# Moving the Pool engine's share of the attention stage's layer norm (squares, power, scaling) to a later pipeline trip

A Trainium2 kernel in raw Bass, reviewed for correctness before it was run.

## The reference

~~~python
import numpy as np
import jax
import jax.numpy as jnp
def _softmax(x, axis=-1):
    return jax.nn.softmax(x, axis=axis)
def _gelu(x):
    return jax.nn.gelu(x, approximate=True)
def _silu(x):
    return jax.nn.silu(x)
def _sigmoid(x):
    return jax.nn.sigmoid(x)
def _layernorm(x, axis=-1, eps=1e-05):
    m = jnp.mean(x, axis=axis, keepdims=True)
    v = jnp.var(x, axis=axis, keepdims=True)
    return (x - m) / jnp.sqrt(v + eps)
def _scatter_add(tgt, idx, src, axis=0):
    return tgt.at[idx].add(src)
def _segment_sum(src, seg, n):
    return jax.ops.segment_sum(src, seg, n)
kernel_name = 'mk_vit_tower_d1_tok_img256_r4_30f2f9'
def setup_inputs(seed: int=0):
    np.random.seed(seed)
    _w = jnp.asarray
    def _rec_inputs():
        import jax
        import jax.numpy as jnp
        _rk = jax.random.key(seed)
        x = -0.000125008 + 0.999885 * jax.random.normal(jax.random.fold_in(_rk, 1), (4, 64, 64, 64), jnp.float32)
        return x
    x = _rec_inputs()
    def _L0_tok_setup():
        import jax, jax.numpy as jnp
        import numpy as np
        DIM = 64
        NH = 8
        WH, WW = (8, 8)
        def _rope_axis(x, axis):
            half = x.shape[-1]
            inv_freq = 1.0 / 10000.0 ** (jnp.arange(0, half, 2, dtype=jnp.float32) / half)
            pos = jnp.arange(x.shape[axis], dtype=jnp.float32)
            ang = pos[:, None] * inv_freq
            cos, sin = (jnp.cos(ang), jnp.sin(ang))
            shape = [1, 1, 1, ang.shape[-1]]
            shape[axis] = ang.shape[0]
            cos = cos.reshape(shape).astype(x.dtype)
            sin = sin.reshape(shape).astype(x.dtype)
            x1, x2 = (x[..., 0::2], x[..., 1::2])
            r1 = x1 * cos - x2 * sin
            r2 = x1 * sin + x2 * cos
            return jnp.stack([r1, r2], axis=-1).reshape(x.shape)
        def _rope2(x):
            half = x.shape[-1] // 2
            return jnp.concatenate([_rope_axis(x[..., :half], 1), _rope_axis(x[..., half:], 2)], axis=-1)
        key = jax.random.key(seed)
        ks = jax.random.split(key, 5)
        B, H, W, C = (32, 64, 64, DIM)
        s = 1.0 / np.sqrt(C)
        return {'x': jax.random.normal(ks[0], (B, H, W, C), dtype=jnp.float32), 'qkv_w': jax.random.uniform(ks[1], (3 * C, C), jnp.float32, -s, s), 'qkv_b': jax.random.uniform(ks[2], (3 * C,), jnp.float32, -s, s), 'proj_w': jax.random.uniform(ks[3], (C, C), jnp.float32, -s, s), 'proj_b': jax.random.uniform(ks[4], (C,), jnp.float32, -s, s)}
    _L0_tok_all = _L0_tok_setup()
    _L0_tok_in = {k: v for k, v in _L0_tok_all.items() if k in ('qkv_w', 'qkv_b', 'proj_w', 'proj_b')}
    del _L0_tok_all
    def _L0_attn_setup():
        import jax, jax.numpy as jnp
        import numpy as np
        B, L, DIN, DT_RANK, N = (4, 512, 64, 16, 16)
        def _selective_scan(u, delta, A, Bm, Cm, D):
            deltaA = jnp.einsum('bld,dn->bldn', delta, A)
            deltaBu = jnp.einsum('bld,bld,bln->bldn', delta, u, Bm)
            shifted = jnp.concatenate([deltaA[:, 1:], jnp.zeros_like(deltaA[:, :1])], axis=1)
            cum = jnp.exp(jnp.flip(jnp.cumsum(jnp.flip(shifted, axis=1), axis=1), axis=1))
            x = deltaBu * cum
            x = jnp.cumsum(x, axis=1) / (cum + 1e-12)
            out = jnp.einsum('bldn,bln->bld', x, Cm)
            return out + u * D
        key = jax.random.key(seed)
        k0, k1, k2 = jax.random.split(key, 3)
        inputs = jax.random.normal(k0, (B, L, DIN), dtype=jnp.float32)
        W_dbc = jax.random.normal(k1, (DIN, DT_RANK + 2 * N), dtype=jnp.float32) * 0.05
        W_dt = jax.random.normal(k2, (DT_RANK, DIN), dtype=jnp.float32) * 0.05
        b_dt = jnp.zeros((DIN,), dtype=jnp.float32)
        A_log = jnp.log(jnp.tile(jnp.arange(1, N + 1, dtype=jnp.float32)[None, :], (DIN, 1)))
        D = jnp.ones((DIN,), dtype=jnp.float32)
        return {'inputs': inputs, 'W_dbc': W_dbc, 'W_dt': W_dt, 'b_dt': b_dt, 'A_log': A_log, 'D': D}
    _L0_attn_all = _L0_attn_setup()
    _L0_attn_in = {k: v for k, v in _L0_attn_all.items() if k in ('W_dbc', 'W_dt', 'b_dt', 'A_log', 'D')}
    del _L0_attn_all
    def _L0_ffn_setup():
        import jax, jax.numpy as jnp
        import numpy as np
        B, K, D = (128, 16, 64)
        E = 32
        H = int(D * 0.25)
        key = jax.random.key(seed)
        ks = jax.random.split(key, 7)
        d_rs = D ** (-0.5)
        h_rs = H ** (-0.5)
        x = jax.random.normal(ks[0], (B, K, D), dtype=jnp.float32)
        router_w = jax.random.uniform(ks[1], (E, D), jnp.float32, -d_rs, d_rs)
        router_b = jax.random.uniform(ks[2], (E,), jnp.float32, -d_rs, d_rs)
        W1 = jax.random.uniform(ks[3], (E, D, H), jnp.float32, -h_rs, h_rs)
        b1 = jax.random.uniform(ks[4], (E, H), jnp.float32, -h_rs, h_rs)
        W2 = jax.random.uniform(ks[5], (E, H, D), jnp.float32, -d_rs, d_rs)
        b2 = jax.random.uniform(ks[6], (E, D), jnp.float32, -d_rs, d_rs)
        return {'x': x, 'router_w': router_w, 'router_b': router_b, 'W1': W1, 'b1': b1, 'W2': W2, 'b2': b2}
    _L0_ffn_all = _L0_ffn_setup()
    _L0_ffn_in = {k: v for k, v in _L0_ffn_all.items() if k in ('router_w', 'router_b', 'W1', 'b1', 'W2', 'b2')}
    del _L0_ffn_all
    return {'x': x, 'L0_tok_qkv_w': _L0_tok_in['qkv_w'], 'L0_tok_qkv_b': _L0_tok_in['qkv_b'], 'L0_tok_proj_w': _L0_tok_in['proj_w'], 'L0_tok_proj_b': _L0_tok_in['proj_b'], 'L0_attn_W_dbc': _L0_attn_in['W_dbc'], 'L0_attn_W_dt': _L0_attn_in['W_dt'], 'L0_attn_b_dt': _L0_attn_in['b_dt'], 'L0_attn_A_log': _L0_attn_in['A_log'], 'L0_attn_D': _L0_attn_in['D'], 'L0_ffn_router_w': _L0_ffn_in['router_w'], 'L0_ffn_router_b': _L0_ffn_in['router_b'], 'L0_ffn_W1': _L0_ffn_in['W1'], 'L0_ffn_b1': _L0_ffn_in['b1'], 'L0_ffn_W2': _L0_ffn_in['W2'], 'L0_ffn_b2': _L0_ffn_in['b2']}
def reference(x, L0_tok_qkv_w, L0_tok_qkv_b, L0_tok_proj_w, L0_tok_proj_b, L0_attn_W_dbc, L0_attn_W_dt, L0_attn_b_dt, L0_attn_A_log, L0_attn_D, L0_ffn_router_w, L0_ffn_router_b, L0_ffn_W1, L0_ffn_b1, L0_ffn_W2, L0_ffn_b2):
    import jax
    import jax.numpy as jnp
    def _L0_tok_ref(x, qkv_w, qkv_b, proj_w, proj_b):
        import jax, jax.numpy as jnp
        import numpy as np
        DIM = 64
        NH = 8
        WH, WW = (8, 8)
        def _rope_axis(x, axis):
            half = x.shape[-1]
            inv_freq = 1.0 / 10000.0 ** (jnp.arange(0, half, 2, dtype=jnp.float32) / half)
            pos = jnp.arange(x.shape[axis], dtype=jnp.float32)
            ang = pos[:, None] * inv_freq
            cos, sin = (jnp.cos(ang), jnp.sin(ang))
            shape = [1, 1, 1, ang.shape[-1]]
            shape[axis] = ang.shape[0]
            cos = cos.reshape(shape).astype(x.dtype)
            sin = sin.reshape(shape).astype(x.dtype)
            x1, x2 = (x[..., 0::2], x[..., 1::2])
            r1 = x1 * cos - x2 * sin
            r2 = x1 * sin + x2 * cos
            return jnp.stack([r1, r2], axis=-1).reshape(x.shape)
        def _rope2(x):
            half = x.shape[-1] // 2
            return jnp.concatenate([_rope_axis(x[..., :half], 1), _rope_axis(x[..., half:], 2)], axis=-1)
        B, H, W, C = x.shape
        hd = C // NH
        N = WH * WW
        xw = x.reshape(B, H // WH, WH, W // WW, WW, C).transpose(0, 1, 3, 2, 4, 5).reshape(-1, N, C)
        qkv = xw @ qkv_w.T + qkv_b
        qkv = qkv.reshape(-1, N, 3, NH, hd).transpose(2, 0, 3, 1, 4)
        q, k, v = (qkv[0], qkv[1], qkv[2])
        q = _rope2(q.reshape(-1, WH, WW, hd)).reshape(-1, NH, N, hd)
        k = _rope2(k.reshape(-1, WH, WW, hd)).reshape(-1, NH, N, hd)
        scale = hd ** (-0.5)
        attn = jax.nn.softmax(q * scale @ jnp.swapaxes(k, -2, -1), axis=-1)
        out = (attn @ v).transpose(0, 2, 1, 3).reshape(-1, N, C)
        out = out.reshape(B, H // WH, W // WW, WH, WW, C).transpose(0, 1, 3, 2, 4, 5).reshape(B, H * W, C)
        return out @ proj_w.T + proj_b
    def _L0_attn_ref(inputs, W_dbc, W_dt, b_dt, A_log, D):
        import jax, jax.numpy as jnp
        import numpy as np
        B, L, DIN, DT_RANK, N = (4, 512, 64, 16, 16)
        def _selective_scan(u, delta, A, Bm, Cm, D):
            deltaA = jnp.einsum('bld,dn->bldn', delta, A)
            deltaBu = jnp.einsum('bld,bld,bln->bldn', delta, u, Bm)
            shifted = jnp.concatenate([deltaA[:, 1:], jnp.zeros_like(deltaA[:, :1])], axis=1)
            cum = jnp.exp(jnp.flip(jnp.cumsum(jnp.flip(shifted, axis=1), axis=1), axis=1))
            x = deltaBu * cum
            x = jnp.cumsum(x, axis=1) / (cum + 1e-12)
            out = jnp.einsum('bldn,bln->bld', x, Cm)
            return out + u * D
        A = -jnp.exp(A_log)
        deltaBC = inputs @ W_dbc
        delta, Bm, Cm = jnp.split(deltaBC, [DT_RANK, DT_RANK + N], axis=-1)
        delta = jax.nn.softplus(delta @ W_dt + b_dt)
        return _selective_scan(inputs, delta, A, Bm, Cm, D)
    def _L0_ffn_ref(x, router_w, router_b, W1, b1, W2, b2):
        import jax, jax.numpy as jnp
        import numpy as np
        B, K, D = (128, 16, 64)
        E = 32
        H = int(D * 0.25)
        xf = x.reshape(-1, D)
        logits = xf @ router_w.T + router_b
        idx = jnp.argmax(logits, axis=-1)
        w1t = jnp.take(W1, idx, axis=0)
        h = jnp.einsum('nd,ndh->nh', xf, w1t) + jnp.take(b1, idx, axis=0)
        h = jax.nn.relu(h)
        w2t = jnp.take(W2, idx, axis=0)
        out = jnp.einsum('nh,nhd->nd', h, w2t) + jnp.take(b2, idx, axis=0)
        out = jax.nn.relu(out)
        return out.reshape(x.shape)
    h = _L0_tok_ref(x, L0_tok_qkv_w, L0_tok_qkv_b, L0_tok_proj_w, L0_tok_proj_b)
    h = h + _L0_attn_ref(_layernorm(h, axis=-1), L0_attn_W_dbc, L0_attn_W_dt, L0_attn_b_dt, L0_attn_A_log, L0_attn_D)
    h = h + _L0_ffn_ref(_layernorm(h, axis=-1), L0_ffn_router_w, L0_ffn_router_b, L0_ffn_W1, L0_ffn_b1, L0_ffn_W2, L0_ffn_b2)
    return h
_drawn_inputs = setup_inputs
def setup_inputs(seed=0):
    import zlib
    import numpy as np
    out = dict(_drawn_inputs(seed))
    spreads = {'L0_attn_b_dt': (0.0, 0.8), 'L0_attn_D': (1.0, 0.2)}
    factors = {'L0_attn_W_dbc': 2.701, 'L0_attn_W_dt': 8.0, 'L0_attn_A_log': 5.462, 'L0_ffn_b1': 3.674}
    for name, (base, spread) in spreads.items():
        noise = np.random.default_rng([zlib.crc32(name.encode()), seed]).standard_normal(out[name].shape)
        drawn = base * np.exp(spread * noise) if base else spread * noise
        out[name] = jnp.asarray(drawn.astype(out[name].dtype))
    for name, factor in factors.items():
        out[name] = (out[name] * factor).astype(out[name].dtype)
    return out
~~~

## The kernel before

This version passed the check below.

Parts that the change does not touch are left out, as marked.

~~~python
from contextlib import ExitStack
import concourse.bass as bass
from concourse import mybir
F32 = mybir.dt.float32
I32 = mybir.dt.int32
ALU = mybir.AluOpType
ACT = mybir.ActivationFunctionType
AX = mybir.AxisListType
P = 128
C = 64
NH, HD = 8, 8
SIDE = 64
L = SIDE * SIDE
BATCH = 4
HALVES = 2
SLOTS = BATCH * L // P
QUADS = SLOTS // 4
CHUNKS = 8
WIN = 64
NS = 16
RANK = 16
NE, HID = 32, 16
BIG = 1e30
SCALE = float(HD) ** -0.5
LN_EPS = 1e-5
SCAN_EPS = 1e-12
TAIL = 64
BLK = 448
BLOCKS = (L - TAIL) // BLK
EXP_ZERO = -104.0
K_IDENT = 0
K_SWAP = K_IDENT + P
K_COSC = K_SWAP + P
K_SINC = K_COSC + 8
K_HEAD = K_SINC + 8
K_COSR = K_HEAD + NH
K_SINR = K_COSR + 32
K_REV = K_SINR + 32
K_SEG = K_REV + NE
K_EYE = K_SEG + 8 * TAIL
K_WIN = K_EYE + NE
K_END = K_WIN + 2
def vit_layer(nc, x, qkv_w, qkv_b, proj_w, proj_b, w_dbc, w_dt, b_dt, a_log, d_skip,
              router_w, router_b, w1, b1, w2, b2, consts, out):
    ctx = ExitStack()
    with ctx:
        def sb(name, shape, dt=F32):
            return ctx.enter_context(nc.sbuf_tensor(name, shape, dt))
        def sem(name):
            return ctx.enter_context(nc.semaphore(name))
        psum = ctx.enter_context(nc.psum_tensor("psum", [P, 8, 512], F32))
# ... lines 52 to 68 left out
        with ExitStack() as st1:
            def sb1(name, shape, dt=F32):
                return st1.enter_context(nc.sbuf_tensor(name, shape, dt))
# ... lines 72 to 127 left out
                            qk, v = n // 8, n % 8
                            dst = (qT, kT)[qk][0:64, half * L:half * L + L].rearrange(
                                "p (s r c) -> p s r c", r=8, c=8)[:, :, v, :]
                            act.wait_ge(qk_done, half * 16 + n + 1)
                            act.activation(dst, banks[4 + n % 4][0:64, :].rearrange("p (s c) -> p s c", c=8),
                                           ACT.Identity, bias=rbias[0:64, qk, v:v + 1],
                                           scale=SCALE if qk == 0 else 1.0).then_inc(q_left, 1)
                    act.wait_ge(row_in, 48)
                @block.gpsimd
                def _(pool):
                    pool.memset(rot[:, :, :, :, :, :], 0.0).then_inc(zeroed, 1)
                    pool.memset(w_v[:, :], 0.0).then_inc(zeroed, 1)
                    pool.memset(w_proj[:, :], 0.0).then_inc(zeroed, 1)
                @block.tensor
                def _(pe):
                    pe.wait_ge(kc_in, 16)
                    pe.wait_ge(w_in, 16 * 6)
                    pe.transpose(banks[2][:, 0:P], wraw[:, :, :], ident)
                    pe.transpose(banks[2][:, P:P + C], wraw2[:, :, :], kc[0:C, 0:C])
                    pe.transpose(banks[2][:, P + C:2 * P], praw[:, :, :], kc[0:C, 0:C]).then_inc(wt_done, 1)
                    pe.wait_ge(bqk_in, 16 * 8)
                    pe.matmul(banks[3][:, 0:2], kc[:, K_SWAP:K_SWAP + P], bqk[:, :],
                              start=True, stop=True).then_inc(wt_done, 1)
                    pe.wait_ge(prep, 3)
                    for n in range(16):
                        rho, j, c4 = n // 8, n // 2 % 4, n % 2
                        pe.wait_ge(x_in[rho * 4 + j], 16)
                        for w in range(2):
                            if n >= 4:
                                pe.wait_ge((x_left, x_right)[w], n - 3)
                            for c in range(4):
                                t0 = rho * SIDE + j * 16 + w * 8 + c4 * 4 + c
                                t = pe.transpose(banks[4 * w + n % 4][0:64, c * P:c * P + P], xin[:, t0, :], ident)
                            t.then_inc(x_turned, 1)
                    pe.wait_ge(x_left, 16)
                    pe.wait_ge(x_right, 16)
                    for half in range(2):
                        pe.wait_ge(rot_ready, 4)
                        xh = xT[:, half * L:half * L + L].rearrange("p (s r c) -> p s r c", r=8, c=8)
                        for n in range(16):
                            qk, v = n // 8, n % 8
                            m = half * 16 + n
                            if m >= 4:
                                pe.wait_ge(q_left, m - 3)
                                pe.wait_ge(q_right, m - 3)
                            bank = banks[4 + n % 4]
                            pe.matmul(bank[0:64, :], rot[:, qk, 0, v], xh[:, :, v, :],
                                      start=True, stop=True)
                            pe.matmul(bank[64:128, :], rot[:, qk, 1, v], xh[:, :, :, v],
                                      start=True, stop=True).then_inc(qk_done, 1)
                @block.vector
                def _(dve):
                    dve.wait_ge(zeroed, 3)
                    dve.wait_ge(wt_done, 1)
                    dve.tensor_copy(w_qkv_t[:, :], banks[2][:, 0:3 * C]).then_inc(wt_copied, 1)
                    for w in range(2):
                        q = slice(64 * w, 64 * w + 64)
                        dve.tensor_copy(w_proj[q, q], banks[2][q, 3 * C:4 * C]).then_inc(wt_copied, 1)
                    dve.wait_ge(wt_copied, 3)
                    for w in range(2):
                        q = slice(64 * w, 64 * w + 64)
                        dve.tensor_copy(w_v[q, q], w_qkv_t[q, 2 * C:3 * C])
                    pairs = w_qkv_t[:, 0:2 * C].rearrange("p (n e) -> p n e", e=2)
                    swaps = w_swap[:, :].rearrange("p (n e) -> p n e", e=2)
                    dve.tensor_copy(swaps[:, :, 0], pairs[:, :, 1]).then_inc(prep, 1)
                    dve.tensor_copy(swaps[:, :, 1], pairs[:, :, 0]).then_inc(prep, 1)
                    dve.wait_ge(wt_done, 2)
                    dve.tensor_copy(bqk_swap[:, :], banks[3][:, 0:2]).then_inc(prep, 1)
                    dve.wait_ge(prep, 3)
                    done = 3
                    for qk in range(2):
                        for eta in range(2):
                            def part(src):
                                v = src[:, qk * C:qk * C + C].rearrange("p (h e d) -> p h e d", e=2, d=4)
                                return v[:, :, eta, :].unsqueeze(1).broadcast_to([P, 8, 8, 4])
                            def trig(at):
                                v = kc[:, at:at + 32].rearrange("p (v d) -> p v d", d=4)
                                return v.unsqueeze(2).broadcast_to([P, 8, 8, 4])
                            dst = [rtmp[:, i].rearrange("p v (h d) -> p v h d", d=4) for i in range(2)]
                            dve.tensor_tensor(dst[0], part(w_qkv_t), trig(K_COSR), ALU.mult).then_inc(prep, 1)
                            dve.tensor_tensor(dst[1], part(w_swap), trig(K_SINR), ALU.mult).then_inc(prep, 1)
                            done += 2
                            dve.wait_ge(prep, done)
                            for w in range(2):
                                q = slice(64 * w, 64 * w + 64)
                                i = dve.tensor_tensor(rot[q, qk, eta, :, w, :], rtmp[q, 0], rtmp[q, 1], ALU.add)
                                i.then_inc(prep, 1)
                            done += 2
                            dve.wait_ge(prep, done)
                            dve.sem_inc(rot_ready, 1)
                    for qk in range(2):
                        dve.tensor_scalar(rb_t[:, :], kc[:, K_COSC:K_COSC + 8], bqk[:, qk:qk + 1],
                                          SCALE if qk == 0 else 1.0, ALU.mult, ALU.mult).then_inc(prep, 1)
                        dve.tensor_scalar(rbias[:, qk, :], kc[:, K_SINC:K_SINC + 8], bqk_swap[:, qk:qk + 1],
                                          SCALE if qk == 0 else 1.0, ALU.mult, ALU.mult).then_inc(prep, 1)
                        done += 2
                        dve.wait_ge(prep, done)
                        dve.tensor_tensor(rbias[:, qk, :], rbias[:, qk, :], rb_t[:, :], ALU.add).then_inc(prep, 1)
                        done += 1
                        dve.wait_ge(prep, done)
                    dve.sem_inc(bias_ready, 1)
                    for n in range(16):
                        copy_x(dve, dve.tensor_copy, n, 1).then_inc(x_right, 1)
                    for half in range(2):
                        for n in range(16):
                            qk, v = n // 8, n % 8
                            dst = (qT, kT)[qk][64:128, half * L:half * L + L].rearrange(
                                "p (s r c) -> p s r c", r=8, c=8)[:, :, :, v]
                            dve.wait_ge(qk_done, half * 16 + n + 1)
                            src = banks[4 + n % 4][64:128, :].rearrange("p (s c) -> p s c", c=8)
                            dve.tensor_scalar(dst, src, SCALE if qk == 0 else 1.0, rbias[64:128, qk, v:v + 1],
                                              ALU.mult, ALU.add).then_inc(q_right, 1)
        attention(nc, dict(kc=kc, h_all=h_all, xT=xT, qT=qT, kT=kT, w_v=w_v, w_proj=w_proj,
                           pb_row=pb_row, bv_col=bv_col, banks=banks, u_all=u_all))
        selective_scan(nc, dict(kc=kc, psum=psum, u=u_all, y=big_b, du=big_a, later=big_c, spare=(w_v, w_proj)),
                       w_dbc, w_dt, b_dt, a_log, d_skip, h_all,
                       (router_w, router_b, w1, b1, w2, b2), out)
def attention(nc, t):
    kc, h_all, xT, qT, kT, u_all, banks = (t[n] for n in ("kc", "h_all", "xT", "qT", "kT", "u_all", "banks"))
    w_v, w_proj, pb_row, bv_col = (t[n] for n in ("w_v", "w_proj", "pb_row", "bv_col"))
    ident = kc[:, K_IDENT:K_IDENT + P]
    with ExitStack() as ctx:
        def sb(name, shape, dt=F32):
            return ctx.enter_context(nc.sbuf_tensor(name, shape, dt))
        def sem(name):
            return ctx.enter_context(nc.semaphore(name))
        q_st = sb("q_st", [P, 4, 2, WIN])
        k_st = sb("k_st", [P, 4, NH, WIN])
        x_st = sb("x_st", [P, 4, 2, WIN])
        top = sb("top", [P, 2, NH])
        low = sb("low", [P, 2, NH, WIN])
        prob = sb("prob", [P, 2, NH * WIN])
        prob_t = sb("prob_t", [P, 2, 512])
        v_st = sb("v_st", [P, 4, 2, 4, 2, HD + 1])
        inv = sb("inv", [P, 2, 2 * 4 * 2])
        o_st = sb("o_st", [P, 4, C])
        o_t = sb("o_t", [P, 2, P])
        nsum = sb("nsum", [P, 4])
        xc = sb("xc", [P, 4, C])
        sq = sb("sq", [P, 4, C])
        ssum = sb("ssum", [P, 4])
        var = sb("var", [P, 4])
        mhalf = sb("mhalf", [P, 4])
        rstd = sb("rstd", [P, 4])
        xh = sb("xh", [P, 4, C])
        q_masked, power_set, v_zeroed, ones_set = sem("q_masked"), sem("power_set"), sem("v_zeroed"), sem("ones_set")
        x_staged, k_masked, scores_done = sem("x_staged"), sem("k_masked"), sem("scores_done")
        top_done, low_done, prob_done = sem("top_done"), sem("low_done"), sem("prob_done")
        turned, prob_t_done, pv_done = sem("turned"), sem("prob_t_done"), sem("pv_done")
        v_done, v_copied = sem("v_done"), sem("v_copied")
        inv_done, o_done, ot_done, ot_copied = sem("inv_done"), sem("o_done"), sem("ot_done"), sem("ot_copied")
        proj_done, h_done, nsum_done, xc_done = sem("proj_done"), sem("h_done"), sem("nsum_done"), sem("xc_done")
        sq_done, ssum_done, var_done = sem("sq_done"), sem("ssum_done"), sem("var_done")
        rstd_done, xh_done = sem("rstd_done"), sem("xh_done")
        u_turned, u_copied = sem("u_turned"), sem("u_copied")
        LAST = QUADS + 4
        def steps(eng, body):
            for i in range(4):
                body(i)
            with eng.Fori(4, QUADS) as i:
                body(i)
            for i in range(QUADS, LAST + 1):
                body(i)
        def live(i, lag):
            return not isinstance(i, int) or 0 <= i - lag < QUADS
        def first(i, lag=0):
            return isinstance(i, int) and i - lag <= 0
        with nc.Block() as block:
            @block.sync
            def _(sp):
                def body(i):
                    if not first(i):
                        sp.wait_ge(v_done, i)
                    for d in range(2):
                        for k in range(2):
                            sp.dma_start(x_st[:, 2 * k:2 * k + 2, d, :], slot_pair(xT, i, k)).then_inc(x_staged, 16)
                body(0)
                with sp.Fori(1, QUADS) as i:
                    body(i)
            @block.gpsimd
            def _(pool):
                pool.memset(mhalf[:, :], -0.5).then_inc(power_set, 1)
                pool.wait_ge(power_set, 1)
                mask = kc[:, K_HEAD:K_HEAD + NH].unsqueeze(2).broadcast_to([P, NH, WIN])
                of_window = kc[:, K_WIN:K_WIN + 2].unsqueeze(1).unsqueeze(3).broadcast_to([P, 2, 2, WIN])
                def mask_q(i, k):
                    if not first(i):
                        pool.wait_ge(scores_done, i * 4 + (2 * k - 2))
                    q = slot_pair(qT, i, k).unsqueeze(2).broadcast_to([P, 2, 2, WIN])
                    pool.tensor_tensor(q_st[:, 2 * k:2 * k + 2], q, of_window, ALU.mult).then_inc(q_masked, 1)
                def mask_k(i, s):
                    if not first(i):
                        pool.wait_ge(scores_done, i * 4 + (s - 3))
                    k = slot_pair(kT, i, s // 2)[:, s % 2, :].unsqueeze(1).broadcast_to([P, NH, WIN])
                    pool.tensor_tensor(k_st[:, s], k, mask, ALU.mult).then_inc(k_masked, 1)
                def body(i):
                    if live(i, 0):
                        mask_k(i, 0)
                        mask_q(i, 0)
                        mask_k(i, 1)
                    if live(i, 3):
                        pool.wait_ge(xc_done, i - 2)
                        pool.tensor_tensor(sq[:, :, :], xc[:, :, :], xc[:, :, :], ALU.mult).then_inc(sq_done, 1)
                    if live(i, 0):
                        mask_k(i, 2)
                        mask_q(i, 1)
                    if live(i, 3):
                        pool.wait_ge(var_done, i - 2)
                        pool.tensor_tensor(rstd[:, :], var[:, :], mhalf[:, :], ALU.pow).then_inc(rstd_done, 1)
                        pool.wait_ge(rstd_done, i - 2)
                        pool.wait_ge(u_turned, i - 3)
                        pool.tensor_tensor(xh[:, :, :], xc[:, :, :],
                                           rstd[:, :].unsqueeze(2).broadcast_to([P, 4, C]), ALU.mult
                                           ).then_inc(xh_done, 1)
                    if live(i, 0):
                        mask_k(i, 3)
                steps(pool, body)
            @block.tensor
            def _(pe):
                pe.wait_ge(ones_set, 2)
                def scores(i, s):
                    pe.wait_ge(k_masked, i * 4 + (s + 1))
                    pe.wait_ge(q_masked, i * 2 + (s // 2 + 1))
                    if not (first(i) and s < 2):
                        pe.wait_ge(low_done, i * 4 + (s - 1))
                    pe.matmul(banks[s % 2][:, :], q_st[:, s], k_st[:, s], start=True, stop=True
                              ).then_inc(scores_done, 1)
                def turn(i, s):
                    pe.wait_ge(prob_done, i * 4 + (s + 1))
                    if not (first(i) and s < 2):
                        pe.wait_ge(prob_t_done, i * 4 + (s - 1))
                    for n in range(4):
                        m = pe.transpose(banks[2 + s % 2][:, n * P:n * P + P],
                                         prob[:, s % 2, n * P:n * P + P], ident)
                    m.then_inc(turned, 1)
                def products(i, s):
                    pe.wait_ge(prob_t_done, i * 4 + (s + 1))
                    pe.wait_ge(v_copied, i * 2 + (s // 2 + 1))
                    if s % 2 == 0 and not first(i):
                        pe.wait_ge(o_done, i * 2 + (s // 2 - 1))
                    o = banks[4 + s // 2][:, (s % 2) * 144:(s % 2) * 144 + 144]
                    for n in range(4):
                        m = pe.matmul(o[:, n * 36:n * 36 + 36], prob_t[:, s % 2, n * P:n * P + P],
                                      v_st[:, s, :, n, :, :], start=(s % 2 == 0 and n == 0), stop=True,
                                      skip_group_check=True)
                    m.then_inc(pv_done, 1)
                def body(i):
                    if live(i, 0):
                        scores(i, 0)
                    if live(i, 1):
                        turn(i - 1, 2)
                        products(i - 1, 1)
                    if live(i, 2):
                        pe.wait_ge(o_done, i * 2 - 2)
                        if not first(i, 2):
                            pe.wait_ge(h_done, i - 2)
                        for n in range(2):
                            m = pe.transpose(banks[7][:, n * P:n * P + P], o_st[:, 2 * n:2 * n + 2, :], ident)
                        m.then_inc(ot_done, 1)
                    if live(i, 0):
                        pe.wait_ge(x_staged, (i + 1) * 64)
                        if not first(i):
                            pe.wait_ge(v_copied, i * 2)
                        for s in range(4):
                            m = pe.matmul(banks[6][:, s * P:s * P + P], x_st[:, s], w_v[:, :],
                                          start=True, stop=True, skip_group_check=True)
                        m.then_inc(v_done, 1)
                        scores(i, 1)
                    if live(i, 1):
                        turn(i - 1, 3)
                        products(i - 1, 2)
                    if live(i, 4):
                        pe.wait_ge(xh_done, i - 3)
                        if live(i, 2):
                            pe.wait_ge(ot_copied, i - 1)
                        else:
                            pe.wait_ge(h_done, QUADS)
                            pe.wait_ge(u_copied, i - 4)
                        for n in range(2):
                            m = pe.transpose(banks[7][:, n * P:n * P + P], xh[:, 2 * n:2 * n + 2, :], ident)
                        m.then_inc(u_turned, 1)
                    if live(i, 0):
                        scores(i, 2)
                        turn(i, 0)
                    if live(i, 1):
                        products(i - 1, 3)
                    if live(i, 0):
                        scores(i, 3)
                        turn(i, 1)
                        products(i, 0)
                    if live(i, 2):
                        pe.wait_ge(ot_copied, i - 1)
                        if live(i, 4):
                            pe.wait_ge(u_copied, i - 3)
                        for n in range(2):
                            m = pe.matmul(banks[7][:, 256 + n * P:256 + n * P + P], o_t[:, n, :], w_proj[:, :],
                                          start=(n == 0), stop=True, skip_group_check=True)
                        m.then_inc(proj_done, 1)
                steps(pe, body)
            @block.scalar
            def _(act):
                act.wait_ge(ones_set, 2)
                def exps(i, s):
                    act.wait_ge(low_done, i * 4 + (s + 1))
                    if not (first(i) and s < 2):
                        act.wait_ge(turned, i * 4 + (s - 1))
                    act.activation(prob[:, s % 2, :], low[:, s % 2], ACT.Exp).then_inc(prob_done, 1)
                def copy_t(i, s):
                    act.wait_ge(turned, i * 4 + (s + 1))
                    if not (first(i) and s < 2):
                        act.wait_ge(pv_done, i * 4 + (s - 1))
                    act.activation(prob_t[:, s % 2, :], banks[2 + s % 2][:, :], ACT.Copy).then_inc(prob_t_done, 1)
                def copy_v(i, hf):
                    act.wait_ge(v_done, i + 1)
                    if not first(i):
                        act.wait_ge(pv_done, i * 4 + (2 * hf - 2))
                    for e in range(2):
                        q = slice(64 * e, 64 * e + 64)
                        src = banks[6][q, hf * 256:hf * 256 + 256].rearrange(
                            "p (sw n e d) -> p sw n e d", n=4, e=2, d=HD)[:, :, :, e, :]
                        dst = v_st[q, 2 * hf:2 * hf + 2, :, :, e, 0:HD].rearrange("p s w n d -> p (s w) n d")
                        a = act.activation(dst, src, ACT.Copy)
                    a.then_inc(v_copied, 1)
                def body(i):
                    if live(i, 1):
                        copy_t(i - 1, 2)
                    if live(i, 0):
                        exps(i, 0)
                    if live(i, 2):
                        act.wait_ge(ot_done, i - 1)
                        if not first(i, 2):
                            act.wait_ge(proj_done, i - 2)
                        for n in range(2):
                            a = act.activation(o_t[:, n, :].rearrange("p (r w c) -> p w r c", w=2, r=8),
                                               banks[7][:, n * P:n * P + P].rearrange("p (w r c) -> p w r c", w=2, r=8),
                                               ACT.Identity, bias=bv_col[:, 0:1])
                        a.then_inc(ot_copied, 1)
                    if live(i, 1):
                        copy_t(i - 1, 3)
                    if live(i, 0):
                        copy_v(i, 0)
                        exps(i, 1)
                    if live(i, 4):
                        act.wait_ge(u_turned, i - 3)
                        j = i - 4
                        at = j // 2 * 512 + j % 2 * 32
                        a = act.activation(raster(u_all, at), banks[7][:, 0:256].rearrange(
                            "p (k r x) -> p k r x", k=2, r=8), ACT.Copy)
                        a.then_inc(u_copied, 1)
                    if live(i, 0):
                        copy_t(i, 0)
                        exps(i, 2)
                        copy_t(i, 1)
                        exps(i, 3)
                        copy_v(i, 1)
                steps(act, body)
            @block.vector
            def _(dve):
                ones = v_st[:, :, :, :, :, HD]
                dve.memset(v_st[:, :, :, :, :, :], 0.0).then_inc(v_zeroed, 1)
                dve.wait_ge(v_zeroed, 1)
                for e in range(2):
                    q = slice(64 * e, 64 * e + 64)
                    dve.memset(v_st[q, :, :, :, e, HD:HD + 1].rearrange("p s w n o -> p (s w) n o"), 1.0
                               ).then_inc(ones_set, 1)
                def lower(i, s):
                    sc = banks[s % 2][:, :].rearrange("p (h k) -> p h k", h=NH)
                    dve.wait_ge(scores_done, i * 4 + (s + 1))
                    dve.tensor_reduce(top[:, s % 2, :], sc, AX.X, ALU.max).then_inc(top_done, 1)
                    dve.wait_ge(top_done, i * 4 + (s + 1))
                    if not (first(i) and s < 2):
                        dve.wait_ge(prob_done, i * 4 + (s - 1))
                    dve.tensor_tensor(low[:, s % 2], sc,
                                      top[:, s % 2, :].unsqueeze(2).broadcast_to([P, NH, WIN]),
                                      ALU.subtract).then_inc(low_done, 1)
                def normalise(i, hf):
                    dve.wait_ge(pv_done, i * 4 + (2 * hf + 2))
                    if not first(i):
                        dve.wait_ge(ot_done, i)
                    o = banks[4 + hf][:, 0:288].rearrange("p (sn w e d) -> p sn w e d", sn=8, w=2, e=2)
                    for w in range(2):
                        q = slice(64 * w, 64 * w + 64)
                        dve.reciprocal(inv[q, hf, :].rearrange("p (sn e) -> p sn e", e=2),
                                       o[q, :, w, :, HD]).then_inc(inv_done, 1)
                    dve.wait_ge(inv_done, i * 4 + (2 * hf + 2))
                    for w in range(2):
                        q = slice(64 * w, 64 * w + 64)
                        m = dve.tensor_tensor(
                            o_st[q, 2 * hf:2 * hf + 2, :].rearrange("p s (n e d) -> p (s n) e d", n=4, e=2),
                            o[q, :, w, :, 0:HD],
                            inv[q, hf, :].rearrange("p (sn e) -> p sn e", e=2).unsqueeze(3).broadcast_to([64, 8, 2, HD]),
                            ALU.mult)
                    m.then_inc(o_done, 1)
                def body(i):
                    if live(i, 0):
                        lower(i, 0)
                    if live(i, 3):
                        h = h_all[:, bass.ds(i * 4 - 12, 4), :]
                        dve.tensor_reduce(nsum[:, :], h, AX.X, ALU.add, negate=True).then_inc(nsum_done, 1)
                        dve.wait_ge(nsum_done, i - 2)
                        if not first(i, 3):
                            dve.wait_ge(xh_done, i - 3)
                        dve.scalar_tensor_tensor(xc[:, :, :], nsum[:, :].unsqueeze(2).broadcast_to([P, 4, C]),
                                                 1.0 / C, h, ALU.mult, ALU.add).then_inc(xc_done, 1)
                    if live(i, 0):
                        lower(i, 1)
                    if live(i, 1):
                        normalise(i - 1, 0)
                    if live(i, 0):
                        lower(i, 2)
                    if live(i, 3):
# ... lines 539 to 541 left out
                        dve.tensor_scalar(var[:, :], ssum[:, :], 1.0 / C, LN_EPS, ALU.mult, ALU.add
                                          ).then_inc(var_done, 1)
                    if live(i, 0):
                        lower(i, 3)
# ... lines 546 to 571 left out
def scan_stages(nc, ctx, kc, psum, u, du, later, y, ident, w_dbc, w_dt, b_dt, a_log, d_skip, spare):
    def sb(name, shape, dt=F32):
        return ctx.enter_context(nc.sbuf_tensor(name, shape, dt))
    def sem(name):
        return ctx.enter_context(nc.semaphore(name))
# ... lines 577 to 601 left out
    CH = HALVES * L // 512
# ... lines 603 to 868 left out
def experts(nc, ctx, kc, psum, y, h_all, ident, moe, out):
    router_w, router_b, w1, b1, w2, b2 = moe
    def sb(name, shape, dt=F32):
        return ctx.enter_context(nc.sbuf_tensor(name, shape, dt))
    def sem(name):
        return ctx.enter_context(nc.semaphore(name))
# ... lines 875 to 899 left out
    y_staged, y_turned, h_done = sem("y_staged"), sem("y_turned"), sem("m_h_done")
    nsum_done, xc_done, sq_done, ssum_done = sem("m_nsum_done"), sem("m_xc_done"), sem("m_sq_done"), sem("m_ssum_done")
    var_done, rstd_done, xh_done = sem("m_var_done"), sem("m_rstd_done"), sem("m_xh_done")
    x_turned, x_copied, logits_done = sem("m_x_turned"), sem("m_x_copied"), sem("logits_done")
    best_done, eq_done, rank_done, chosen = sem("best_done"), sem("eq_done"), sem("rank_done"), sem("chosen")
# ... lines 905 to 907 left out
    LAST = QUADS + 2
    HID_BANK = (4, 5, 7, 4)
# ... lines 910 to 920 left out
    with nc.Block() as block:
# ... lines 922 to 938 left out
        def _(pool):
# ... lines 940 to 944 left out
            def body(i):
                if not live(i, 0):
                    return
                pool.wait_ge(xc_done, i + 1)
                pool.tensor_tensor(sq[:, :, :], xc[:, :, :], xc[:, :, :], ALU.mult).then_inc(sq_done, 1)
                pool.wait_ge(var_done, i + 1)
                pool.tensor_tensor(rstd[:, :], var[:, :], mhalf[:, :], ALU.pow).then_inc(rstd_done, 1)
                pool.wait_ge(rstd_done, i + 1)
                if not first(i):
                    pool.wait_ge(comb_turned, i)
# ... lines 955 to 1056 left out
        def _(dve):
# ... lines 1058 to 1063 left out
            def body(i):
# ... lines 1065 to 1071 left out
                if live(i, 0):
# ... lines 1073 to 1082 left out
                    dve.scalar_tensor_tensor(xc[:, :, :], nsum[:, :].unsqueeze(2).broadcast_to([P, 4, C]),
                                             1.0 / C, h, ALU.mult, ALU.add).then_inc(xc_done, 1)
                if live(i, 1):
                    lg = psum[:, 2, 0:4 * NE].rearrange("p (s e) -> p s e", s=4)
# ... lines 1087 to 1110 left out
                if live(i, 0):
# ... lines 1112 to 1114 left out
                    dve.tensor_scalar(var[:, :], ssum[:, :], 1.0 / C, LN_EPS, ALU.mult, ALU.add
                                      ).then_inc(var_done, 1)
            steps(dve, body)
_INS = ['x', 'L0_tok_qkv_w', 'L0_tok_qkv_b', 'L0_tok_proj_w', 'L0_tok_proj_b', 'L0_attn_W_dbc',
# ... lines 1119 to 1145 left out
def kernel(**inputs):
# ... lines 1147 to 1151 left out
    for name in _INS:
        a = np.ascontiguousarray(inputs[name])
        arrays[f"in_{name}"] = a
        args.append(nc.dram_tensor(f"in_{name}", a.shape, mybir.dt.from_np(a.dtype), kind="ExternalInput").ap())
    arrays["constants"] = constants()
    args.append(nc.dram_tensor("constants", (P, K_END), F32, kind="ExternalInput").ap())
    args.append(nc.dram_tensor("out_0", (BATCH, L, C), F32, kind="ExternalOutput").ap())
# ... lines 1159 to 1162 left out
~~~

## The change

The Pool engine masks queries and keys for group `i` and also does part of the layer norm for an older group. The change has Pool take up that layer norm four trips behind instead of three, so that by then Vector has had a whole trip to produce `xc`. Pool should then be less often held up between two masks. The wait values move by one along with the lag, so each group still waits for the same event.

~~~diff
--- before.py
+++ after.py
@@ -324,19 +324,20 @@
                     if live(i, 0):
                         mask_k(i, 0)
                         mask_q(i, 0)
                         mask_k(i, 1)
-                    if live(i, 3):
-                        pool.wait_ge(xc_done, i - 2)
+                    if live(i, 4):
+                        pool.wait_ge(xc_done, i - 3)
                         pool.tensor_tensor(sq[:, :, :], xc[:, :, :], xc[:, :, :], ALU.mult).then_inc(sq_done, 1)
                     if live(i, 0):
                         mask_k(i, 2)
                         mask_q(i, 1)
-                    if live(i, 3):
-                        pool.wait_ge(var_done, i - 2)
+                    if live(i, 4):
+                        pool.wait_ge(var_done, i - 3)
                         pool.tensor_tensor(rstd[:, :], var[:, :], mhalf[:, :], ALU.pow).then_inc(rstd_done, 1)
-                        pool.wait_ge(rstd_done, i - 2)
-                        pool.wait_ge(u_turned, i - 3)
+                        pool.wait_ge(rstd_done, i - 3)
+                        if not first(i, 4):
+                            pool.wait_ge(u_turned, i - 4)
                         pool.tensor_tensor(xh[:, :, :], xc[:, :, :],
                                            rstd[:, :].unsqueeze(2).broadcast_to([P, 4, C]), ALU.mult
                                            ).then_inc(xh_done, 1)
                     if live(i, 0):
~~~

## The check

The check is the build for the chip, then a run in the instruction-level simulator with its race detector on. The run must end, and the outputs must be finite and agree with the reference within bounds. The ways it can end:

A. it passes
B. a data race: two accesses to the same memory (SBUF, PSUM or DRAM) that nothing orders, a PSUM bank conflict among them
C. a semaphore race: a wait that different increments can meet, or an increment or clear that is not ordered with a wait and can change what the wait sees
D. deadlock or hang: instructions wait on each other for ever, whether the build finds the cycle, the simulator stops, or the run times out
E. NaN or inf turns up in an output or on the way
F. wrong values: finite, but they differ from the reference by more than the check allows
G. a read of memory that was never written or still holds another tile's data, or an access out of bounds
H. the build refuses the kernel: no space, an operand or instruction that the hardware rules do not allow, or a check of the builder such as low-precision accumulation
I. the chip stops the program with an error

## The review, before the run

**What changes per group.** Let j be the group whose layer norm Pool handles. Before, j = i-3; now j = i-4.
- `xc_done` was waited at i-2 and is now i-3; both are j+1.
- `var_done` and `rstd_done` are also j+1 in both versions.
- `u_turned` was i-3 and is now i-4; both are j.

The data edges per group are therefore unchanged. Only Pool's program order relative to the masks differs, so the main risk is a wait cycle, because Vector and TensorE keep their old lags.

**Counts at the ends.** QUADS = 32 and LAST = 36.
- Pool now runs the work at i = 4..35, which is groups 0..31, so `sq_done`, `rstd_done` and `xh_done` each reach 32.
- Static trips 0..3 skip it, since `live(3, 4)` tests -1.
- In the `Fori` at i = 4, `first(i, 4)` is False, so the wait becomes `u_turned >= 0`. This is harmless; the old static trip 3 also waited for 0.
- The last group runs at i = 35. TensorE waits there for `xh_done >= 32`, and Pool for `u_turned >= 31`, given by TensorE at trip 34.

**Cycle hunt, Vector on Pool.** The place that deserves the least trust is Vector's variance at trip i, still under `live(i, 3)`. The reduction lines are left out, but it must consume `sq` of group i-3. Pool now makes that in trip i+1, after `mask_k(i+1,0)`, `mask_q(i+1,0)` and `mask_k(i+1,1)`.
- Those masks need `scores_done` at 4i+1, 4i+2 and 4i+2, so at most `scores(i,1)`.
- `scores(i,1)` needs `low_done >= 4i`, which is `lower(i-1,3)` in Vector's previous trip.
- TensorE's value products before it need `v_copied >= 2i`. ScalarE gives this after `exps(i-1,3)`, which again needs `lower(i-1,3)`.
- The `ot` transposes before it need `normalise(i-2,1)` and `h_done` of group i-3, both from Vector before trip i.

Nothing on this path needs Vector beyond its wait at trip i. Had `sq` stood after `mask_k(i+1,2)` or `mask_q(i+1,1)`, it would have needed `scores(i,2)` or `scores(i,3)`; those need `lower(i,0)` and `lower(i,1)`, which also come before the variance.

**Vector's `xc`.** At trip i it waits for `xh_done >= i-3`, which is `xh` of group i-4, made by Pool in trip i. That needs `var` of group i-4 (Vector trip i-1) and `scores_done >= 4i` through `mask_q(i,1)`. `scores(i-1,3)` needs `lower(i-1,1)` and `mask_k(i-1,3)`. All are earlier.

**TensorE.** Its `u` transposes at trip i wait for `xh_done >= i-3`, now from the same Pool trip instead of the one before. They stand ahead of `scores(i,2)`. Pool's `xh` needs only scores up to `scores(i-1,3)`, plus `u_turned >= i-4` from TensorE trip i-1. No cycle.

**Tail.** Vector trip 34 writes `xc` of group 31 after `xh` of group 30 (Pool trip 34), then waits for `sq` of group 31 (Pool trip 35). Pool has no masks there and reaches it.

**Buffer reuse.**
- `sq` of j+1 waits for `xc_done` j+2, which Vector issues after reducing `sq` of j.
- `xc` of j+1 waits for `xh_done >= j+1`.
- `var` and `rstd` of j+1 follow `xc` of j+1, hence `xh` of j.
- `xh` of j waits for `u_turned >= j`, so TensorE has read group j-1.
- `k_st` and `q_st` keep their `scores_done` guards.

**Bank 7.** TensorE's order, `ot_copied`, `u_copied` and `h_done` are untouched, so transposes and projections stay apart from ScalarE's and Vector's reads.

**Semaphores.** Each of the ones touched is raised by one engine, in order, and never cleared in the loop.

**Numerics, shapes, space.** The same instructions run on the same operands; no tile is added. The new wait expressions have the same form as the old ones.

The cost is time: Vector may stall for Pool's next trip. That does not affect the check.

Chances: A 92%, B 2%, C 1%, D 3%, E 0.5%, F 0.5%, G 0.3%, H 0.5%, I 0.2%.

Forecast: A

## The result

The version passed the check.

## Which parts matter

Each of these was run through the same check:

- the change without its part at lines 328 to 329 (from `if live(i, 3):`) of the kernel before: deadlocked ("DeadlockException: Deadlock detected! / simulate(): machine quiescent with 7 timeline(s) still parked — deadlock: /   core 0 I-1192: parked on SemWait { wait: SyncWait { sync_type: semaphore, id: 151, ant_name: Some("xh_done"), wait_mode: sem_ge_reg, wait_value: None, wait_reg: Some("PE_tmp_1189") }, receive_overhead_ns: 12 }")
- the change without its part at lines 334 to 338 (from `if live(i, 3):`) of the kernel before: deadlocked ("DeadlockException: Deadlock detected! / simulate(): machine quiescent with 9 timeline(s) still parked — deadlock: /   core 0 I-1083: parked on SemWait { wait: SyncWait { sync_type: semaphore, id: 129, ant_name: Some("k_masked"), wait_mode: sem_ge_imm, wait_value: Some(16), wait_reg: None }, receive_overhead_ns: 12 }")

## Why

The change moves two pieces of Pool's work from lag 3 to lag 4 and lowers each wait value by one. Each group j therefore still waits for the same counts: `xc_done`, `var_done` and `rstd_done` at j+1, `u_turned` at j. Only Pool's program order moves, so the main risk is a wait cycle. The passing run shows there is none.

**`xc`, one buffer shared by Vector and Pool.** In trip i, from trip 4 on, Vector writes `xc` of group i-3 after `dve.wait_ge(xh_done, i - 3)`, that is, after `xh` of group i-4. Pool makes that `xh` in its own trip i, after `pool.wait_ge(xc_done, i - 3)`, which Vector met in trip i-1. The chain always runs to something earlier.

The first run with a part left out keeps the squares at lag 3.
- In trip 4 Pool stands at `pool.wait_ge(xc_done, i - 2)`, value 2, ahead of `xh` of group 0.
- Vector in trip 4 stands at `xh_done` >= 1, ahead of its second `xc_done`.
- Each needs what lies behind the other's wait.

The printed waiter is TensorE on `xh_done` with a register value. That fits `pe.wait_ge(xh_done, i - 3)` inside `Fori`, whose first trip is 4. The two other waiters are traced from the code, not printed.

**Squares before variance.** Vector's variance for group i-3 stands in its trip i and needs `sq`, which Pool now makes in trip i+1. Pool first passes `mask_k(i+1,0)`, `mask_q(i+1,0)` and `mask_k(i+1,1)`. These need at most 4i+2 scores, so `scores(i,1)`. That needs `low_done` >= 4i, given in Vector's trip i-1.

The second run leaves the power and scaling at lag 3.
- In trip 3 Pool skips the squares, masks three of four keys, and stands at `var_done` >= 1.
- The variance needs `sq` of group 0, which lies in Pool's trip 4.
- `mask_k(3,3)` stands behind Pool's wait, so `k_masked` stops at 3*4+3 = 15.

The message shows an immediate wait for 16, which is `scores(3,3)`. The Vector lines that read `sq` are left out, but the count agrees.

**The two halves belong together.** For one group, `sq` must precede `var_done`. For consecutive groups, `xh` of one must precede `sq` of the next. Each half moved alone breaks one of these.

**`u_turned`.** Left at i-3 under lag 4, Pool would wait for the turn of the very group whose `xh` it is about to write, while TensorE waits for that `xh`. Not run. The guard `if not first(i, 4):` never skips anything: trips 0 to 3 fail `live(i, 4)`, and in `Fori` trip 4 the value is 0.

**Ends.** Pool does groups 0 to 31 in trips 4 to 35, within `LAST` = 36, so `xh_done` reaches 32, the largest value TensorE waits for.

The evidence does not settle whether the later trip saves time. The runs also do not show how much slack is left: moving the squares behind further masks, or using lag 5, was not run.

## On a chip

No run on a chip is shown, so the time gained or lost is open. By the Trainium skill's GPSIMD Engine Reference, Pool shares SBUF interfaces with VectorE instructions that have two SBUF inputs, as Vector's `xc` instruction has, so stalls may fall differently there. The order itself rests on the semaphore waits in the code.

## The review in hindsight

The forecast was right. The deciding step was to leave the per-group counts, which are unchanged, and trace Vector's variance in trip i against Pool's trip i+1, ending at `scores(i,1)` and `lower(i-1,3)`. It rightly marked the left-out reduction as something inferred.

One small gap: under "Vector's `xc`" it lists what `xh` of group i-4 needs, namely `var` and the scores, but not that Pool in the same trip must first pass `pool.wait_ge(xc_done, i - 3)`. That wait is met by Vector's trip i-1, so the conclusion stands. It is, however, the very edge that closes the cycle in the first run with a part left out, where its value is i-2. The review also did not say that the two moved blocks hold only as a pair.

## What to carry to other kernels

When work on one engine moves to another pipeline trip, equal counts per group are not enough: list what stands ahead of each wait in that engine's program order and in the orders of the engines it waits on, and check that no chain comes back to the wait it began at. With a single buffer passed back and forth, such as `xc`, find all the steps that must move together; here either half moved alone deadlocked. Compute the first stuck value by hand, as 15 against 16 for `k_masked`, since it can name the trip.
